# A change to a kernel

A Trainium2 kernel in Tile for eight cores. Each change is traced through the code before it is run; then its result is given, and at the end why.

## The inputs

From the reference program:

~~~python
kernel_name = 'mk_macaron_d1_jaxref_r4_9fc58e'
_drawn_inputs = setup_float32
def setup_float32(seed: int=0):
    np.random.seed(seed)
    _w = jnp.asarray
    def _L0_attn_setup():
        import math
        import jax, jax.numpy as jnp
        import numpy as np
        N_HEAD = 16
        X_INT = -100.0
        Y_INT = 1.0
        POWER = 2
        DIVISOR = 1000.0
        def polymax(x):
            m = Y_INT / X_INT
            lin_cond = (x >= X_INT) & (x <= 0)
            x_lin = jnp.where(lin_cond, x, 0.0)
            lin = jnp.where(lin_cond, m * x_lin + Y_INT, 0.0)
            pos_cond = x > 0
            x_pos = jnp.where(pos_cond, x, 0.0)
            poly = jnp.where(pos_cond, x_pos ** POWER + Y_INT, 0.0)
            return (poly + lin) / DIVISOR
        key = jax.random.key(0)
        k1, k2, k3 = jax.random.split(key, 3)
        B, T, C = (2, 512, 256)
        x = jax.random.normal(k1, (B, T, C), dtype=jnp.float32)
        W_attn = jax.random.normal(k2, (C, 3 * C), dtype=jnp.float32) * (1.0 / math.sqrt(C))
        W_proj = jax.random.normal(k3, (C, C), dtype=jnp.float32) * (1.0 / math.sqrt(C))
        return {'x': x, 'W_attn': W_attn, 'W_proj': W_proj}
    _L0_attn_in = _L0_attn_setup()
    def _L0_ffn_setup():
        import jax, jax.numpy as jnp
        import numpy as np
        key = jax.random.key(0)
        k1, k2, k3, k4, k5 = jax.random.split(key, 5)
        d_in, d_out, r = (256, 256, 32)
        x = jax.random.normal(k1, (8, 2048, d_in), dtype=jnp.float32)
        W = jax.random.normal(k2, (d_out, d_in), dtype=jnp.float32) * (1.0 / np.sqrt(d_in))
        b = jax.random.normal(k3, (d_out,), dtype=jnp.float32) * 0.01
        V_r = jax.random.normal(k4, (d_in, r), dtype=jnp.float32) * (1.0 / np.sqrt(d_in))
        C = jax.random.normal(k5, (d_out, r), dtype=jnp.float32) * (1.0 / np.sqrt(r))
        return {'x': x, 'W': W, 'b': b, 'V_r': V_r, 'C': C}
    _L0_ffn_in = _L0_ffn_setup()
    _d = {'L0_attn_x': _L0_attn_in['x'], 'L0_attn_W_attn': _L0_attn_in['W_attn'], 'L0_attn_W_proj': _L0_attn_in['W_proj'], 'L0_ffn_W': _L0_ffn_in['W'], 'L0_ffn_b': _L0_ffn_in['b'], 'L0_ffn_V_r': _L0_ffn_in['V_r'], 'L0_ffn_C': _L0_ffn_in['C']}
    _x0 = _d['L0_attn_x']
    _d['L0_attn_x'] = jax.random.normal(jax.random.fold_in(jax.random.key(0), 1), (4, 2048, 256), dtype=_x0.dtype)
    del _x0
    return _d
def setup_float32(seed=0):
    import zlib
    import numpy as np
    out = dict(_drawn_inputs(seed))
    spreads = {}
    factors = {'L0_ffn_b': 6.456}
    for name, (base, spread) in spreads.items():
        noise = np.random.default_rng([zlib.crc32(name.encode()), seed]).standard_normal(out[name].shape)
        drawn = base * np.exp(spread * noise) if base else spread * noise
        out[name] = jnp.asarray(drawn.astype(out[name].dtype))
    for name, factor in factors.items():
        out[name] = (out[name] * factor).astype(out[name].dtype)
    return out
def setup_inputs():
    return {k: jnp.asarray(v).astype(jnp.bfloat16) for k, v in setup_float32(0).items()}
~~~

## The kernel

This version passes the check below.

~~~python
import concourse.bass as bass
from concourse import mybir
BF = mybir.dt.bfloat16
F32 = mybir.dt.float32
ALU = mybir.AluOpType
AF = mybir.ActivationFunctionType
ET = mybir.EngineType
P = 128
H = 64
NCH = 8
EPS = 1e-5
GROUPS = [list(range(8))]
QS = 25.0
def input_shard_spec():
    return {"L0_attn_x": (("core_a", "core_b"), None, None)}
def kernel(tc, ins, outs):
    nc = tc.nc
    with tc.sbuf_pool(name="const", bufs=1) as cp:
        bufs = dict(
            ev=[cp.tile([P, 8, 512], BF, name=f"ev{g}") for g in range(4)],
            every=[cp.tile([P, 8, 256], BF, name=f"every{c}") for c in range(NCH)],
        )
        with tc.collective(replica_groups=GROUPS, sems=12,
                           shared_outs=[t[:] for t in bufs["ev"] + bufs["every"]]) as cc:
            body(tc, nc, ins, outs, cp, bufs, cc)
def body(tc, nc, ins, outs, cp, bufs, cc):
    x_in = ins["L0_attn_x"]
    w_attn = ins["L0_attn_W_attn"]
    w_proj = ins["L0_attn_W_proj"]
    w_ffn = ins["L0_ffn_W"]
    b_ffn = ins["L0_ffn_b"]
    v_r = ins["L0_ffn_V_r"]
    c_r = ins["L0_ffn_C"]
    out = outs[0]
    nc.scalar.preload_act_table_set("sqrt_and_others")
    w_sb = cp.tile([P, 2, 256], BF, name="w_sb")
    nc.sync.dma_start(out=w_sb[:], in_=w_ffn[:, :].rearrange("(a p) d -> p a d", p=P))
    vr_sb = cp.tile([P, 2, 32], BF, name="vr_sb")
    nc.sync.dma_start(out=vr_sb[:], in_=v_r[:, :].rearrange("(a p) r -> p a r", p=P))
    pid = nc.sync.partition_id()
    half = pid % 2
    peer = nc.s_assert_within(pid + 1 - 2 * half, 0, 7)
    xv = x_in[:, :, :].rearrange("b (c four p) d -> (b four) p c d", four=4, p=H)
    x_own = cp.tile([P, NCH, 256], BF, name="x_own")
    for g in range(4):
        s = slice(2 * g, 2 * g + 2)
        nc.sync.dma_start(out=x_own[0:H, s, :], in_=xv[bass.ds(half, 1), :, s, :].rearrange("o p c d -> (o p) c d"))
        nc.sync.dma_start(out=x_own[H:P, s, :], in_=xv[bass.ds(3 - half, 1), :, s, :].rearrange("o p c d -> (o p) c d"))
    c_sb = cp.tile([P, 2, 32], BF, name="c_sb")
    nc.scalar.dma_start(out=c_sb[:], in_=c_r[:, :].rearrange("(a p) r -> p a r", p=P))
    b_sb = cp.tile([1, 256], BF, name="b_sb")
    nc.scalar.dma_start(out=b_sb[:], in_=b_ffn[:].rearrange("(o d) -> o d", o=1))
    wkv = cp.tile([P, 2, 512], BF, name="wkv")
    nc.scalar.dma_start(out=wkv[:], in_=w_attn[:, 256:768].rearrange("(a p) d -> p a d", p=P))
    wq_raw = cp.tile([P, 2, 256], BF, name="wq_raw")
    nc.scalar.dma_start(out=wq_raw[:], in_=w_attn[:, 0:256].rearrange("(a p) d -> p a d", p=P))
    ident = cp.tile([P, P], BF, name="ident")
    ones_row = cp.tile([1, P], BF, name="ones_row")
    eps_t = cp.tile([P, 1], F32, name="eps_t")
    gtab = cp.tile([P, 2], F32, name="gtab")
    gate = cp.tile([P, 1], F32, name="gate")
    wp = cp.tile([P, 4, 256], BF, name="wp")
    wq = cp.tile([P, 2, 4, P], BF, name="wq")
    wk = cp.tile([P, 2, 4, P], BF, name="wk")
    aug = cp.tile([P, 4], F32, name="aug")
    aug1 = cp.tile([P, 1], F32, name="aug1")
    bdm = cp.tile([P, 4], F32, name="bdm")
    mlo = cp.tile([P, 1], F32, name="mlo")
    mhi = cp.tile([P, 1], F32, name="mhi")
    glo = cp.tile([P, 1], F32, name="glo")
    ghi = cp.tile([P, 1], F32, name="ghi")
    cmask = cp.tile([P, 2, 4, H], F32, name="cmask")
    nmask = cp.tile([P, 2, 4, H], F32, name="nmask")
    kT = cp.tile([P, 4, 16, P], BF, name="kT")
    qT = cp.tile([P, 4, NCH, P], BF, name="qT")
    kn = cp.tile([P, 4, 16, 32], BF, name="kn")
    vn = cp.tile([P, 16, 256], BF, name="vn")
    x1o = cp.tile([P, NCH, 256], BF, name="x1o")
    sbd = cp.tile([P, NCH, 2, 4, 4, 32], BF, name="sbd")
    U = cp.tile([P, 16, 4, 16], F32, name="U")
    weff = cp.tile([P, 2, 256], BF, name="weff")
    bh = cp.tile([1, 256], BF, name="bh")
    xT1 = [cp.tile([P, 2, 256], BF, name=f"xh2T{g}") for g in range(4)]
    XT = [cp.tile([P, 2, 2, 2, P], BF, name=f"XT{g}") for g in range(4)]
    load = {"act": 0.0, "dve": 0.0, "pool": 0.0}
    with tc.manual_schedule(engines={ET.PE, ET.Activation, ET.DVE, ET.Pool}):
        nc.gpsimd.memset(ident[:].bitcast(F32), 0.0)
        nc.gpsimd.affine_select(out=ident[:], in_=ident[:], pattern=[[-1, P]], compare_op=ALU.not_equal,
                                fill=1.0, base=0, channel_multiplier=1)
        nc.vector.memset(gtab[:, 0:1], 0.0)
        nc.vector.memset(gtab[:, 1:2], 1.0)
        nc.sync.dma_start(out=gate[:], in_=gtab[:, bass.ds(half, 1)])
        nc.vector.memset(eps_t[:], EPS)
        nc.vector.memset(ones_row[:], 1.0)
        nc.vector.memset(mlo[:], 0.0)
        nc.vector.memset(mlo[0:H, :], 1.0)
        nc.vector.memset(wp[:].bitcast(F32), 0.0)
        for hh in range(4):
            nc.sync.dma_start(
                out=wp[32 * hh : 32 * hh + 16, :, :],
                in_=w_proj[:, :].rearrange("(hg hh e) d -> hh e hg d", hg=4, hh=4)[hh],
            )
        nc.vector.memset(wq[:].bitcast(F32), 0.0)
        nc.vector.memset(wk[:].bitcast(F32), 0.0)
        nc.vector.memset(U[:, 0], 0.0)
        def consts_pool():
            nc.gpsimd.memset(aug[:], 0.0)
            nc.gpsimd.affine_select(out=aug[:], in_=aug[:], pattern=[[-32, 4]], compare_op=ALU.not_equal,
                                    fill=1.0, base=-16, channel_multiplier=1)
            nc.gpsimd.memset(bdm[:], -1.0)
            nc.gpsimd.affine_select(out=bdm[:], in_=bdm[:], pattern=[[-32, 4]], compare_op=ALU.is_ge,
                                    fill=0.0, base=0, channel_multiplier=1)
            nc.gpsimd.affine_select(out=bdm[:], in_=bdm[:], pattern=[[32, 4]], compare_op=ALU.is_ge,
                                    fill=0.0, base=31, channel_multiplier=-1)
            for a in range(2):
                nc.gpsimd.tensor_scalar(
                    out=wk[:, a].rearrange("p g (h r) -> p g h r", r=32)[:, :, :, 0:16],
                    in0=wkv[:, a, 0:256].rearrange("p (g h r) -> p g h r", g=4, h=4),
                    scalar1=1.0, scalar2=0.0, op0=ALU.mult, op1=ALU.add)
                nc.gpsimd.tensor_scalar(
                    out=wq[:, a].rearrange("p g (h r) -> p g h r", r=32)[:, :, :, 0:16],
                    in0=wq_raw[:, a].rearrange("p (g h r) -> p g h r", g=4, h=4),
                    scalar1=QS, scalar2=0.0, op0=ALU.mult, op1=ALU.add)
        def consts_pool2():
            nc.gpsimd.memset(kn[:].bitcast(F32)[:, :, :, 8:16], 0.0)
            nc.gpsimd.memset(kn[:, :, :, 16:17], 1.0)
            nc.gpsimd.memset(cmask[:], 1.0)
            nc.gpsimd.affine_select(out=cmask[0:H, 0], in_=cmask[0:H, 0], pattern=[[0, 4], [1, H]], compare_op=ALU.is_ge,
                                    fill=0.0, base=0, channel_multiplier=-1)
            nc.gpsimd.affine_select(out=cmask[:, 1], in_=cmask[:, 1], pattern=[[0, 4], [1, H]], compare_op=ALU.is_ge,
                                    fill=0.0, base=H, channel_multiplier=-1)
            nc.gpsimd.memset(sbd[:].bitcast(F32).rearrange("p c w g h r -> p (c w g h) r")[:, :, 8:16], 0.0)
        def rstd_a(pool, mv, n, tag):
            sd = pool.tile([P, n, 1], F32, name=f"sd_{tag}", tag=f"sd_{tag}")
            nc.scalar.activation(sd[:], mv[:, :, 1:2], AF.Sqrt, bias=eps_t[:])
            return sd
        def rstd_b(pool, mv, sd, n, tag):
            rs = pool.tile([P, n, 1], F32, name=f"rs_{tag}", tag=f"rs_{tag}")
            nc.vector.reciprocal(rs[:], sd[:])
            nm = pool.tile([P, n, 1], F32, name=f"nm_{tag}", tag=f"nm_{tag}")
            nc.vector.scalar_tensor_tensor(out=nm[:], in0=mv[:, :, 0:1], scalar=-1.0, in1=rs[:],
                                           op0=ALU.mult, op1=ALU.mult)
            return rs, nm
        kmap = [0, 1, 2, 3]
        def proj_steps(g, psum):
            steps = []
            def kv_step(u, w):
                b = 4 * g + 2 * u + w
                st = {}
                def pe():
                    st["p"] = ps = psum()
                    for k in range(2):
                        nc.tensor.matmul(ps[:], XT[g][:, k, u, w, :], wkv[:, k, :], start=(k == 0), stop=(k == 1))
                def ev():
                    ps = st["p"]
                    nc.scalar.copy(kn[:, 2 * u + w, :, 0:16], ps[:, 0:256].rearrange("p (h r) -> p h r", h=16))
                    if load["act"] + 0.264 < load["dve"] + 0.331:
                        nc.scalar.copy(vn[:, b, :], ps[:, 256:512])
                        load["act"] += 0.264
                    else:
                        nc.vector.tensor_copy(out=vn[:, b, :], in_=ps[:, 256:512])
                        load["dve"] += 0.331
                    load["act"] += 0.264
                return pe, ev
            def k_step(hg):
                st = {}
                def pe():
                    st["p"] = ps = psum()
                    for k in range(2):
                        nc.tensor.matmul(ps[:], wk[:, k, hg, :], XT[g][:, k].rearrange("p c w i -> p (c w i)"),
                                         start=(k == 0), stop=(k == 1))
                def ev():
                    dst = kT[:, hg, 4 * g : 4 * g + 4, :].rearrange("p b i -> p (b i)")
                    if load["act"] + 0.478 < load["dve"] + 0.598:
                        nc.scalar.copy(dst, st["p"][:])
                        load["act"] += 0.478
                    else:
                        nc.vector.tensor_copy(out=dst, in_=st["p"][:])
                        load["dve"] += 0.598
                return pe, ev
            def q_step(hp):
                st = {}
                def pe():
                    st["p"] = ps = psum()
                    for u in range(2):
                        for k in range(2):
                            nc.tensor.matmul(ps[:, 256 * u : 256 * u + 256], wq[:, k, 2 * hp + u, :], xT1[g][:, k, :],
                                             start=(k == 0), stop=(k == 1), skip_group_check=True)
                def ev():
                    qd = qT[:, 2 * hp : 2 * hp + 2, 2 * g : 2 * g + 2, :].rearrange("p u c i -> p u (c i)")
                    qs = st["p"][:].rearrange("p (u i) -> p u i", u=2)
                    if load["act"] + 0.57 < load["dve"] + 0.6:
                        nc.scalar.activation(qd, qs, AF.Identity, bias=aug1[:])
                        load["act"] += 0.57
                    else:
                        nc.vector.tensor_scalar(out=qd, in0=qs, scalar1=aug1[:], scalar2=None, op0=ALU.add)
                        load["dve"] += 0.6
                return pe, ev
            def state_step(u):
                c = 2 * g + u
                st = {}
                def pe():
                    st["p"] = ps = psum()
                    for w in range(2 if c < NCH - 1 else 1):
                        for hg in range(4):
                            for hh in range(4):
                                h = 4 * hg + hh
                                o = w * 64 + hg * 16
                                nc.tensor.matmul(ps[32 * hh : 32 * hh + 32, o : o + 16], kn[:, 2 * u + w, h, :],
                                                 vn[:, 2 * c + w, 16 * h : 16 * h + 16], start=True, stop=True,
                                                 skip_group_check=True)
                def ev():
                    sp = st["p"][:, 0:128].rearrange("p (w g r) -> p w g r", w=2, g=4)
                    for w in range(2 if c < NCH - 1 else 1):
                        b = 2 * c + w
                        nc.vector.tensor_tensor(out=U[:, b + 1], in0=sp[:, w], in1=U[:, b], op=ALU.add)
                    nc.gpsimd.tensor_tensor(
                        sbd[:, c].rearrange("p w g h r -> p (w g) h r")[:, :, :, 0:16],
                        U[:, 2 * c : 2 * c + 2].rearrange("p w g r -> p (w g) r").unsqueeze(2).to_broadcast([P, 8, 4, 16]),
                        bdm[:].unsqueeze(1).unsqueeze(3).to_broadcast([P, 8, 4, 16]), ALU.mult)
                    load["dve"] += 0.27
                    load["pool"] += 1.0
                return pe, ev
            for u in range(2):
                for w in range(2):
                    steps.append(kv_step(u, w))
            steps += [k_step(hg) for hg in range(4)]
            steps += [q_step(0), q_step(1), state_step(0), state_step(1)]
            return steps
        with tc.sbuf_pool(name="small", bufs=2) as small:
            with tc.sbuf_pool(name="p1", bufs=4) as wp1, tc.psum_pool(name="ps1", bufs=2) as ps1:
                T = [dict() for _ in range(NCH)]
                mv1 = {}
                sd1 = {}
                rn1 = {}
                def weights():
                    nc.scalar.mul(bh[:], b_sb[:], 0.5)
                    rt = ps1.tile([P, 512], BF, name="rt", tag="T")
                    vrT = cp.tile([32, 512], BF, name="vrT")
                    for a in range(2):
                        nc.tensor.transpose(rt[0:32, a * P : a * P + P], vr_sb[:, a, :], ident[:])
                        nc.tensor.transpose(rt[0:32, 256 + a * P : 256 + a * P + P], c_sb[:, a, :], ident[:])
                    nc.scalar.copy(vrT[:], rt[0:32, :])
                    for k in range(2):
                        wps = ps1.tile([P, 256], F32, name="wps", tag="X", bufs=3)
                        for ob in range(2):
                            nc.tensor.matmul(wps[:, ob * P : ob * P + P], w_sb[:, ob, k * P : k * P + P], ident[:],
                                             start=(ob == 0), stop=False, skip_group_check=True)
                        nc.tensor.matmul(wps[:], vrT[:, k * P : k * P + P], vrT[:, 256:512], start=False, stop=True,
                                         skip_group_check=True)
                        nc.scalar.mul(weff[:, k, :], wps[:], 0.5)
                def bn1(t):
                    g = t // 2
                    if t % 2 == 0:
                        mv1[g] = wp1.tile([P, 2, 2], F32, name="mv1")
                    st = wp1.tile([P, 6], F32, name="st")
                    nc.vector.bn_stats(st[:], x_own[:, t, :])
                    nc.vector.bn_aggr(mv1[g][:, t % 2, :], st[:])
                    if t % 2 == 1:
                        sd1[g] = rstd_a(wp1, mv1[g], 2, "a")
                def xh(t):
                    g = t // 2
                    if t % 2 == 0:
                        rn1[g] = rstd_b(wp1, mv1[g], sd1[g], 2, "a")
                    rs, nm = rn1[g]
                    T[t]["xh"] = x = wp1.tile([P, 256], BF, name="xh")
                    nc.gpsimd.tensor_scalar(out=x[:], in0=x_own[:, t, :], scalar1=rs[:, t % 2], scalar2=nm[:, t % 2],
                                            op0=ALU.mult, op1=ALU.add)
                def peA(t):
                    T[t]["X"] = X = ps1.tile([P, 256], F32, name="X", tag="X", bufs=3)
                    nc.tensor.matmul(X[:], ident[:], x_own[:, t, :], start=True, stop=False, skip_group_check=True)
                    nc.tensor.matmul(X[:], ones_row[:], bh[:], start=False, stop=False, skip_group_check=True)
                    Tt = ps1.tile([P, 2, P], BF, name="Tt", tag="T")
                    for k in range(2):
                        nc.tensor.transpose(Tt[:, k, :], T[t]["xh"][:, k * P : k * P + P], ident[:])
                    T[t]["xT"] = xT = wp1.tile([P, 2, P], BF, name="xT")
                    nc.scalar.copy(xT[:], Tt[:])
                def peB(t):
                    X, xT = T[t]["X"], T[t]["xT"]
                    for k in range(2):
                        nc.tensor.matmul(X[:], xT[:, k, :], weff[:, k, :], start=False, stop=(k == 1), skip_group_check=True)
                    nc.scalar.copy(x1o[:, t, :], X[:])
                def bn2(t):
                    st = wp1.tile([P, 6], F32, name="st2")
                    nc.vector.bn_stats(st[:], x1o[:, t, :])
                    T[t]["mv"] = mv = wp1.tile([P, 1, 2], F32, name="mv2")
                    nc.vector.bn_aggr(mv[:, 0, :], st[:])
                    T[t]["sd"] = rstd_a(wp1, mv, 1, "b")
                def xh2(t):
                    rs, nm = rstd_b(wp1, T[t]["mv"], T[t]["sd"], 1, "b")
                    T[t]["xh2"] = x = wp1.tile([P, 256], BF, name="xh2")
                    nc.vector.tensor_scalar(out=x[:], in0=x1o[:, t, :], scalar1=rs[:, 0], scalar2=nm[:, 0],
                                            op0=ALU.mult, op1=ALU.add)
                def peC(t):
                    g = t // 2
                    Tt = ps1.tile([P, 2, P], BF, name="T2", tag="T")
                    for k in range(2):
                        nc.tensor.transpose(Tt[:, k, :], T[t]["xh2"][:, k * P : k * P + P], ident[:])
                    nc.scalar.copy(xT1[g][:, :, (t % 2) * P : (t % 2) * P + P], Tt[:])
                    if t % 2 == 1:
                        send(g)
                def place(g, src, who):
                    for w in range(2):
                        o = H * (w ^ who)
                        nc.sync.dma_start(
                            out=XT[g][:, :, :, w, o : o + H].rearrange("p k c i -> p (k c) i"),
                            in_=src.rearrange("p (kc w i) -> p kc w i", kc=4, w=2)[:, :, w, :])
                def send(g):
                    ev = bufs["ev"][g]
                    inc = cc.remote_dma_broadcast_einops(ev[:], xT1[g][:].rearrange("p k i -> p (k i)"),
                                                         remote_sem=cc.sems[g], repeat="R p f -> S p R f")
                    cc.wait_inc(cc.sems[g], inc, acquire=[ev[:]])
                    place(g, xT1[g][:].rearrange("p k i -> p (k i)"), 0)
                    place(g, ev[:, bass.ds(peer, 1), :].rearrange("p o f -> p (o f)"), 1)
                def ps_proj():
                    return ps1.tile([P, 512], F32, name="pq", tag="Q", bufs=3)
                weights()
                stages = [(0, bn1), (3, xh), (4, peA), (5, peB), (6, bn2), (7, xh2), (8, peC)]
                projq = []
                for k in range(NCH + 9):
                    if k == 1:
                        consts_pool()
                    if k == 3:
                        nc.vector.tensor_reduce(out=aug1[:], in_=aug[:], axis=mybir.AxisListType.X, op=ALU.max)
                        nc.vector.scalar_tensor_tensor(out=bdm[:], in0=aug[:], scalar=1.0001e4, in1=bdm[:],
                                                       op0=ALU.mult, op1=ALU.add)
                        nc.vector.tensor_scalar(out=bdm[:], in0=bdm[:], scalar1=1e4, scalar2=None, op0=ALU.min)
                        nc.vector.tensor_scalar(out=mhi[:], in0=mlo[:], scalar1=-1.0, scalar2=1.0, op0=ALU.mult, op1=ALU.add)
                        nc.vector.scalar_tensor_tensor(out=glo[:], in0=mhi[:], scalar=gate[:], in1=mlo[:],
                                                       op0=ALU.mult, op1=ALU.add)
                        nc.vector.tensor_tensor(out=ghi[:], in0=mlo[:], in1=gate[:], op=ALU.mult)
                        nc.vector.tensor_scalar(out=ghi[:], in0=ghi[:], scalar1=-1.0, scalar2=1.0, op0=ALU.mult, op1=ALU.add)
                    if k == 9:
                        consts_pool2()
                        nc.vector.tensor_scalar(out=cmask[:, 0], in0=cmask[:, 0], scalar1=glo[:], scalar2=None, op0=ALU.mult)
                        nc.vector.tensor_scalar(out=cmask[:, 1], in0=cmask[:, 1], scalar1=ghi[:], scalar2=None, op0=ALU.mult)
                        nc.vector.tensor_scalar(out=nmask[:], in0=cmask[:], scalar1=-1.0, scalar2=None, op0=ALU.mult)
                    for lag, fn in reversed(stages):
                        if 0 <= k - lag < NCH:
                            fn(k - lag)
                for g in range(2):
                    steps = proj_steps(g, ps_proj)
                    prev = None
                    for pe, ev in steps:
                        pe()
                        if prev:
                            prev()
                        prev = ev
                    prev()
            load.update(act=0.0, dve=0.0, pool=0.0)
            with tc.sbuf_pool(name="at", bufs=8) as at, tc.sbuf_pool(name="ep", bufs=2) as ep, \
                    tc.psum_pool(name="psA", bufs=3) as psA, \
                    tc.psum_pool(name="psY", bufs=1) as psY, tc.psum_pool(name="psG", bufs=1) as psG:
                slots = []
                for c in range(NCH):
                    mk = lambda kind, b, t: dict(c=c, kind=kind, b=b, t=t)
                    seq = []
                    F = list(range(4 * c // 2))
                    if not F:
                        seq += [[mk("dd", 0, 0), mk("a", 0, 1)], [mk("a", 0, 0), mk("dd", 0, 1)]]
                    else:
                        seq += [[mk("full", F[0], 0), mk("full", F[0], 1)],
                                [mk("dd", 2 * c, 0), mk("full", F[1], 1)],
                                [mk("a", 2 * c, 0), mk("a", 2 * c, 1)],
                                [mk("full", F[1], 0), mk("dd", 2 * c, 1)]]
                        seq += [[mk("full", b, 0), mk("full", b, 1)] for b in F[2:]]
                    for i, s in enumerate(seq):
                        slots.append(dict(c=c, items=s, first=(i == 0), last=(i == len(seq) - 1)))
                ys = {}
                chains = []
                front = []
                proj = []
                for g in (2, 3):
                    proj += proj_steps(g, lambda: psG.tile([P, 512], F32, name="pg", tag="g"))
                def score_ops(I):
                    c, b, t, kind, sc = I["c"], I["b"], I["t"], I["kind"], I["sc"]
                    ops = []
                    for hg in range(4):
                        for u in range(2):
                            ps = slice(32 * (2 * t + u), 32 * (2 * t + u) + 32)
                            if kind == "full":
                                ops.append((sc[:, u, hg * P : hg * P + P], kT[ps, hg, b, :], qT[ps, hg, c, :]))
                            elif kind == "a":
                                ops.append((sc[:, u, hg * H : hg * H + H], kT[ps, hg, b, :], qT[ps, hg, c, H:P]))
                    if kind == "dd":
                        for hg in range(4):
                            for w in range(2):
                                for u in range(2):
                                    ps = slice(32 * (2 * t + u), 32 * (2 * t + u) + 32)
                                    o = w * 256 + hg * H
                                    ops.append((sc[:, u, o : o + H], kT[ps, hg, b + w, :], qT[ps, hg, c, w * H : w * H + H]))
                    return ops
                def merge(l0, l1, k):
                    res = []
                    i = j = 0
                    while i < len(l0) or j < len(l1):
                        res += l0[i : i + k] + l1[j : j + k]
                        i += k
                        j += k
                    return res
                def do_scores(n):
                    for I in slots[n]["items"]:
                        I["r"] = at.tile([P, 2, 512], BF, name="r")
                        if I["kind"] == "dd":
                            I["lm"] = at.tile([P, 2, 512], BF, name="lm", tag="lm", bufs=2)
                        I["sc"] = psA.tile([P, 2, 512], F32, name="sc")
                    for o, l, r in merge(*[score_ops(I) for I in slots[n]["items"]], 2):
                        nc.tensor.matmul(o, l, r, start=True, stop=True, skip_group_check=True)
                def relu(dst, src, n):
                    a, d = 0.051 + n * 0.000833, 0.065 + n * 0.00104
                    if load["act"] + a <= load["dve"] + d:
                        load["act"] += a
                        nc.scalar.activation(dst, src, AF.Relu)
                    else:
                        load["dve"] += d
                        nc.vector.tensor_scalar(out=dst, in0=src, scalar1=0.0, scalar2=None, op0=ALU.max)
                mb = cmask[:].rearrange("p w g i -> p (w g i)").unsqueeze(1).to_broadcast([P, 2, 512])
                nb = nmask[:].rearrange("p w g i -> p (w g i)").unsqueeze(1).to_broadcast([P, 2, 512])
                def do_evac(n):
                    items = slots[n]["items"]
                    for I in items:
                        if I["kind"] == "dd":
                            load["dve"] += 2.27
                    for I in items:
                        kind, r, sc = I["kind"], I["r"], I["sc"]
                        if kind == "full":
                            relu(r[:], sc[:], 1024)
                        elif kind == "a":
                            relu(r[:, :, 0:256], sc[:, :, 0:256], 512)
                        else:
                            nc.vector.scalar_tensor_tensor(out=r[:], in0=sc[:], scalar=0.0, in1=mb, op0=ALU.max, op1=ALU.mult)
                            nc.vector.scalar_tensor_tensor(out=I["lm"][:], in0=sc[:], scalar=-1e4, in1=nb,
                                                           op0=ALU.add, op1=ALU.mult)
                def do_square(n):
                    for I in slots[n]["items"]:
                        r = I["r"]
                        I["r2"] = r2 = at.tile([P, 2, 512], BF, name="r2")
                        w = 256 if I["kind"] == "a" else 512
                        f = w / 512
                        np_ = 0
                        if load["pool"] + 1.107 * f <= load["dve"] + 0.6 * f:
                            load["pool"] += 1.107 * f
                            np_ = 1
                            nc.gpsimd.tensor_tensor(r2[:, 0, 0:w], r[:, 0, 0:w], r[:, 0, 0:w], ALU.mult)
                        load["dve"] += 0.07 + 0.267 * f * (2 - np_)
                        nc.vector.tensor_tensor(r2[:, np_:2, 0:w], r[:, np_:2, 0:w], r[:, np_:2, 0:w], ALU.mult)
                def av_ops(I):
                    b, t, kind, r, r2 = I["b"], I["t"], I["kind"], I["r"], I["r2"]
                    passes = [r, r2] if kind != "dd" else [r, I["lm"], r2]
                    units = {"full": [(b, 0, 0, P)], "a": [(b, 0, H, P)], "dd": [(b, 0, 0, H), (b + 1, 256, H, P)]}[kind]
                    ops = []
                    for rr in passes:
                        for vb, c0, y0, y1 in units:
                            n = y1 - y0
                            for hg in range(4):
                                for u in range(2):
                                    hh = 2 * t + u
                                    h = 4 * hg + hh
                                    ops.append((hh, hg, y0, y1, vn[:, vb, 16 * h : 16 * h + 16],
                                                rr[:, u, c0 + hg * n : c0 + hg * n + n]))
                    return ops
                def do_av(n):
                    S = slots[n]
                    c = S["c"]
                    if S["first"]:
                        y = psY.tile([P, 4, P], F32, name="y")
                        ys[c] = y
                        for w in range(2):
                            for hg in range(4):
                                nc.tensor.matmul(y[:, hg, w * H : w * H + H],
                                                 sbd[:, c, w, hg].rearrange("p h r -> p (h r)"),
                                                 qT[:, hg, c, w * H : w * H + H],
                                                 start=(hg == 0 and w == 0), stop=False, skip_group_check=True)
                    y = ys[c]
                    for hh, hg, y0, y1, l, r in merge(*[av_ops(I) for I in S["items"]], 2):
                        nc.tensor.matmul(y[32 * hh : 32 * hh + 16, hg, y0:y1], l, r, start=False, stop=False,
                                         skip_group_check=True)
                    if S["last"]:
                        yT = ep.tile([P, 4, P], BF, name="yT")
                        nc.scalar.mul(yT[:], y[:], 1e-7)
                        load["act"] += 0.48
                        chains.append([n + 4, phase3(c, yT)])
                def phase3(c, yT):
                    st = {}
                    def x_pe():
                        X = psG.tile([P, 512], F32, name="X3", tag="g")
                        st["X"] = X
                        nc.tensor.matmul(X[:, 0:256], ident[:], x1o[:, c, :], start=True, stop=False, skip_group_check=True)
                        for hg in range(4):
                            nc.tensor.matmul(X[:, 0:256], yT[:, hg, :], wp[:, hg, :], start=False, stop=(hg == 3),
                                             skip_group_check=True)
                    def x_ev():
                        st["x2"] = x2 = ep.tile([P, 256], F32, name="x2")
                        nc.scalar.copy(x2[:], st["X"][:, 0:256])
                        st3 = ep.tile([P, 6], F32, name="st3")
                        nc.vector.bn_stats(st3[:], st["X"][:, 0:256])
                        st["mv"] = mv3 = ep.tile([P, 1, 2], F32, name="mv3")
                        nc.vector.bn_aggr(mv3[:, 0, :], st3[:])
                        load["act"] += 0.27
                        load["dve"] += 0.45
                    def sq():
                        st["sd"] = rstd_a(ep, st["mv"], 1, "c")
                        load["act"] += 0.19
                    def xh3():
                        rs3, nm3 = rstd_b(ep, st["mv"], st["sd"], 1, "c")
                        st["xh"] = x = ep.tile([P, 256], BF, name="xh3")
                        nc.vector.tensor_scalar(out=x[:], in0=st["x2"][:], scalar1=rs3[:, 0], scalar2=nm3[:, 0],
                                                op0=ALU.mult, op1=ALU.add)
                        load["dve"] += 0.5
                    def t_pe():
                        st["T"] = Tt = psG.tile([P, 2, P], BF, name="T3", tag="g")
                        for k in range(2):
                            nc.tensor.transpose(Tt[:, k, :], st["xh"][:, k * P : k * P + P], ident[:])
                    def t_ev():
                        st["xT"] = xT = ep.tile([P, 2, P], BF, name="xT3")
                        nc.scalar.copy(xT[:], st["T"][:])
                        load["act"] += 0.27
                    def f_pe():
                        st["F"] = F = psG.tile([P, 512], F32, name="F3", tag="g")
                        nc.tensor.matmul(F[:, 0:256], ones_row[:], bh[:], start=True, stop=False, skip_group_check=True)
                        for k in range(2):
                            nc.tensor.matmul(F[:, 0:256], st["xT"][:, k, :], weff[:, k, :], start=False, stop=(k == 1),
                                             skip_group_check=True)
                    def f_ev():
                        st["o"] = o_t = ep.tile([P, 256], BF, name="o_t", bufs=4)
                        nc.vector.tensor_tensor(out=o_t[:], in0=st["F"][:, 0:256], in1=st["x2"][:], op=ALU.add)
                        load["dve"] += 0.33
                    def send():
                        every = bufs["every"][c]
                        sem = cc.sems[4 + c]
                        inc = cc.remote_dma_broadcast_einops(every[:], st["o"][:], remote_sem=sem, repeat="R p f -> S p R f")
                        cc.wait_inc(sem, inc, acquire=[every[:]])
                        ov = out[:, :, :].rearrange("b (c four p) d -> c four p b d", four=4, p=H)
                        ev = every[:].rearrange("p (b two) d -> p b two d", two=2)
                        for w in range(2):
                            for two in range(2):
                                q = two if w == 0 else 3 - two
                                nc.sync.dma_start(out=ov[c, q], in_=ev[H * w : H * w + H, :, two, :])
                    return [("pe", x_pe, x_ev, 2), ("ew", sq, None, 1), ("ew", xh3, None, 2), ("pe", t_pe, t_ev, 3),
                            ("pe", f_pe, f_ev, 2), ("ew", send, None, 0)]
                def slot(n):
                    for fn in front:
                        fn()
                    front.clear()
                    pes = []
                    for ch in chains:
                        if ch[0] > n and n < N + 2:
                            continue
                        kind, fn, ev, gap = ch[1][0]
                        if kind == "pe":
                            if pes:
                                continue
                            pes.append(fn)
                            front.append(ev)
                        else:
                            fn()
                        ch[1].pop(0)
                        ch[0] = n + gap
                    chains[:] = [ch for ch in chains if ch[1]]
                    if not pes and proj:
                        pe, ev = proj.pop(0)
                        pes.append(pe)
                        front.append(ev)
                    if n < N:
                        do_scores(n)
                        do_evac(n)
                    for fn in pes:
                        fn()
                    if 1 <= n <= N:
                        do_square(n - 1)
                    if 2 <= n <= N + 1:
                        do_av(n - 2)
                N = len(slots)
                n = 0
                while n < N + 2 or chains or front:
                    slot(n)
                    n += 1
~~~

## The check

Each version is built for the chip and then run in the instruction-level simulator with its race detector on. The run must end, and the outputs must be finite and agree with the reference within bounds. A version can fail by a data race, a semaphore race, a deadlock, NaN or inf, wrong values, a read of memory that it has not written, or a refusal by the build. The simulator fills memory that was never written with NaN and refuses most reads of bytes that still belong to an earlier tile. Tile gives a tile its slot at its first write; tiles of one tag take their slots in the order in which the code first writes them, while other ready work may be reordered; a deadlock over slots is found when the kernel is built.

## Change 1, to the kernel above

~~~diff
--- before.py
+++ after.py
@@ -32,11 +32,10 @@
     v_r = ins["L0_ffn_V_r"]
     c_r = ins["L0_ffn_C"]
     out = outs[0]
-    nc.scalar.preload_act_table_set("sqrt_and_others")
     w_sb = cp.tile([P, 2, 256], BF, name="w_sb")
-    nc.sync.dma_start(out=w_sb[:], in_=w_ffn[:, :].rearrange("(a p) d -> p a d", p=P))
+    nc.scalar.dma_start(out=w_sb[:], in_=w_ffn[:, :].rearrange("(a p) d -> p a d", p=P))
     vr_sb = cp.tile([P, 2, 32], BF, name="vr_sb")
-    nc.sync.dma_start(out=vr_sb[:], in_=v_r[:, :].rearrange("(a p) r -> p a r", p=P))
+    nc.scalar.dma_start(out=vr_sb[:], in_=v_r[:, :].rearrange("(a p) r -> p a r", p=P))
     pid = nc.sync.partition_id()
     half = pid % 2
     peer = nc.s_assert_within(pid + 1 - 2 * half, 0, 7)
@@ -54,6 +53,7 @@
     nc.scalar.dma_start(out=wkv[:], in_=w_attn[:, 256:768].rearrange("(a p) d -> p a d", p=P))
     wq_raw = cp.tile([P, 2, 256], BF, name="wq_raw")
     nc.scalar.dma_start(out=wq_raw[:], in_=w_attn[:, 0:256].rearrange("(a p) d -> p a d", p=P))
+    nc.scalar.preload_act_table_set("sqrt_and_others")
     ident = cp.tile([P, P], BF, name="ident")
     ones_row = cp.tile([1, P], BF, name="ones_row")
     eps_t = cp.tile([P, 1], F32, name="eps_t")
@@ -153,14 +153,15 @@
                         nc.tensor.matmul(ps[:], XT[g][:, k, u, w, :], wkv[:, k, :], start=(k == 0), stop=(k == 1))
                 def ev():
                     ps = st["p"]
-                    nc.scalar.copy(kn[:, 2 * u + w, :, 0:16], ps[:, 0:256].rearrange("p (h r) -> p h r", h=16))
-                    if load["act"] + 0.264 < load["dve"] + 0.331:
+                    kd, ks = kn[:, 2 * u + w, :, 0:16], ps[:, 0:256].rearrange("p (h r) -> p h r", h=16)
+                    if load["act"] + 0.53 < load["dve"] + 0.66:
+                        nc.scalar.copy(kd, ks)
                         nc.scalar.copy(vn[:, b, :], ps[:, 256:512])
-                        load["act"] += 0.264
+                        load["act"] += 0.53
                     else:
+                        nc.vector.tensor_copy(out=kd, in_=ks)
                         nc.vector.tensor_copy(out=vn[:, b, :], in_=ps[:, 256:512])
-                        load["dve"] += 0.331
-                    load["act"] += 0.264
+                        load["dve"] += 0.66
                 return pe, ev
             def k_step(hg):
                 st = {}
@@ -315,8 +316,7 @@
                 def ps_proj():
                     return ps1.tile([P, 512], F32, name="pq", tag="Q", bufs=3)
                 weights()
-                stages = [(0, bn1), (3, xh), (4, peA), (5, peB), (6, bn2), (7, xh2), (8, peC)]
-                projq = []
+                stages = [(4, peA), (8, peC), (5, peB), (7, xh2), (6, bn2), (0, bn1), (3, xh)]
                 for k in range(NCH + 9):
                     if k == 1:
                         consts_pool()
@@ -325,20 +325,20 @@
                         nc.vector.scalar_tensor_tensor(out=bdm[:], in0=aug[:], scalar=1.0001e4, in1=bdm[:],
                                                        op0=ALU.mult, op1=ALU.add)
                         nc.vector.tensor_scalar(out=bdm[:], in0=bdm[:], scalar1=1e4, scalar2=None, op0=ALU.min)
+                    if k == 9:
+                        consts_pool2()
                         nc.vector.tensor_scalar(out=mhi[:], in0=mlo[:], scalar1=-1.0, scalar2=1.0, op0=ALU.mult, op1=ALU.add)
                         nc.vector.scalar_tensor_tensor(out=glo[:], in0=mhi[:], scalar=gate[:], in1=mlo[:],
                                                        op0=ALU.mult, op1=ALU.add)
                         nc.vector.tensor_tensor(out=ghi[:], in0=mlo[:], in1=gate[:], op=ALU.mult)
                         nc.vector.tensor_scalar(out=ghi[:], in0=ghi[:], scalar1=-1.0, scalar2=1.0, op0=ALU.mult, op1=ALU.add)
-                    if k == 9:
-                        consts_pool2()
                         nc.vector.tensor_scalar(out=cmask[:, 0], in0=cmask[:, 0], scalar1=glo[:], scalar2=None, op0=ALU.mult)
                         nc.vector.tensor_scalar(out=cmask[:, 1], in0=cmask[:, 1], scalar1=ghi[:], scalar2=None, op0=ALU.mult)
                         nc.vector.tensor_scalar(out=nmask[:], in0=cmask[:], scalar1=-1.0, scalar2=None, op0=ALU.mult)
-                    for lag, fn in reversed(stages):
+                    for lag, fn in stages:
                         if 0 <= k - lag < NCH:
                             fn(k - lag)
-                for g in range(2):
+                for g in range(1):
                     steps = proj_steps(g, ps_proj)
                     prev = None
                     for pe, ev in steps:
@@ -370,8 +370,9 @@
                 chains = []
                 front = []
                 proj = []
-                for g in (2, 3):
-                    proj += proj_steps(g, lambda: psG.tile([P, 512], F32, name="pg", tag="g"))
+                for g in (1, 2, 3):
+                    proj += [(a, b, g) for a, b in proj_steps(g, lambda: psG.tile([P, 512], F32, name="pg", tag="g"))]
+                need = {g: min(i for i, S in enumerate(slots) if S["c"] == 2 * g) for g in (1, 2, 3)}
                 def score_ops(I):
                     c, b, t, kind, sc = I["c"], I["b"], I["t"], I["kind"], I["sc"]
                     ops = []
@@ -400,7 +401,7 @@
                     return res
                 def do_scores(n):
                     for I in slots[n]["items"]:
-                        I["r"] = at.tile([P, 2, 512], BF, name="r")
+                        I["r"] = at.tile([P, 2, 512], BF, name="r", bufs=10)
                         if I["kind"] == "dd":
                             I["lm"] = at.tile([P, 2, 512], BF, name="lm", tag="lm", bufs=2)
                         I["sc"] = psA.tile([P, 2, 512], F32, name="sc")
@@ -479,7 +480,7 @@
                         yT = ep.tile([P, 4, P], BF, name="yT")
                         nc.scalar.mul(yT[:], y[:], 1e-7)
                         load["act"] += 0.48
-                        chains.append([n + 4, phase3(c, yT)])
+                        chains.append([max(n + LAG + 2, 8), phase3(c, yT)])
                 def phase3(c, yT):
                     st = {}
                     def x_pe():
@@ -543,8 +544,12 @@
                         fn()
                     front.clear()
                     pes = []
+                    if proj and any(sum(1 for e in proj if e[2] <= g) >= need[g] - n - 1 for g in {e[2] for e in proj}):
+                        pe, ev, _ = proj.pop(0)
+                        pes.append(pe)
+                        front.append(ev)
                     for ch in chains:
-                        if ch[0] > n and n < N + 2:
+                        if ch[0] > n and n < N + LAG:
                             continue
                         kind, fn, ev, gap = ch[1][0]
                         if kind == "pe":
@@ -558,7 +563,7 @@
                         ch[0] = n + gap
                     chains[:] = [ch for ch in chains if ch[1]]
                     if not pes and proj:
-                        pe, ev = proj.pop(0)
+                        pe, ev, _ = proj.pop(0)
                         pes.append(pe)
                         front.append(ev)
                     if n < N:
@@ -568,10 +573,16 @@
                         fn()
                     if 1 <= n <= N:
                         do_square(n - 1)
-                    if 2 <= n <= N + 1:
-                        do_av(n - 2)
+                    if LAG <= n <= N + LAG - 1:
+                        do_av(n - LAG)
+                    if n < 7 and len(pes) == 1 and front and proj:
+                        front.pop(0)()
+                        pe, ev, _ = proj.pop(0)
+                        pe()
+                        front.append(ev)
                 N = len(slots)
+                LAG = 3
                 n = 0
-                while n < N + 2 or chains or front:
+                while n < N + LAG or chains or front:
                     slot(n)
                     n += 1
~~~

### Trace

1. The hunks, in order.
- `w_sb` and `vr_sb` loads move from the sync to the scalar queue; `preload_act_table_set` moves after the scalar loads.
- `kv_step.ev`: both evacuations (`kn`, `vn`) go to one engine, chosen by `load`.
- `stages` is reordered and no longer reversed; `projq` goes.
- `mhi`, `glo` and `ghi` move from trip k=3 to k=9.
- `for g in range(1)`: only group 0 is projected in the first phase, through `ps1`.
- `proj` now holds groups 1, 2 and 3 as triples on `psG` tag "g"; `need` is new.
- `r` gets `bufs=10`.
- The chain start becomes `max(n + LAG + 2, 8)`.
- A forced `proj` pop is placed before the chain loop.
- `do_av` lags by `LAG` = 3; a second `proj` step runs in slots 0 to 6; the loop end follows `LAG`.

2. Loads and table preload. Each tile keeps its name, its load stands before `weights()`, and Tile tracks the dependence. The Trainium skill's DMA page allows plain DMAs issued from ACT. This closes.

3. `kv_step.ev`. `nc.vector.tensor_copy(out=kd, in_=ks)` reads fp32 PSUM and writes bf16 SBUF, which the PSUM page permits for VectorE. The shapes are [P,16,16] on both sides. `kn` is shared by the groups; group g's `state_step` precedes group g+1's `kv_step` in the list, so the write-after-read is tracked. This closes.

4. Stage order, trip k=8: `peA(4)`, `peC(0)`, `peB(3)`, `xh2(1)`, `bn2(2)`, `xh(5)`. Each needs something from an earlier trip: `xh(4)` at k=7, `xh2(0)` at k=7, `peA(3)` at k=7, `bn2(1)` at k=7, `peB(2)` at k=7. `xh(5)` uses `rn1[2]`, made by `xh(4)` at k=7 from `sd1[2]`, made by `bn1(5)` at k=5. At most two `X` tiles are live out of 3, and each "T" tile is copied out in its own stage. `xh(0)` at k=3 follows `bn1(1)` at k=1. This closes.

5. Masks. `glo` and `ghi` are read by the `cmask` multiplications in the same k==9 block, after their writes; `mlo` and `gate` are older. This closes.

6. Slot map. Chunk 0 has 2 slots and chunk c ≥ 1 has 4 + (2c−2) = 2c+2. The starts are 0, 2, 6, 12, 20, 30, 42, 56, with N = 72. Hence `need` = {1: 6, 2: 20, 3: 42}. Each group has 4 kv + 4 k + 2 q + 2 state = 12 steps, 36 in all.

7. Does group 1 arrive in time? Slots 0 to 5 each pop two steps, with `front.pop(0)()` between them, so the single "g" buffer is evacuated before its next write. All 12 steps are emitted by slot 5, and the last `ev` comes at the start of slot 6, before `do_scores(6)`. No chain can be ready before slot 8, so the popped `front` entry is a projection's. This closes.

8. Does `lm` with `bufs=2` survive lag 3? The dd slots are 0, 1, 3, 5, 7, 9 and so on. The third `lm` is written in `do_evac(3)` and reuses slot 0's buffer, whose reader `do_av(0)` is emitted later in slot 3. DVE waits there. On PE, `do_scores(3)` needs `sc` tiles evacuated in slots 1 and 2, the projection `pe` needs a "g" evacuation already emitted, and `do_av(0)` needs `r`, `r2` and `lm` from earlier slots. PE can therefore reach `do_av(0)` without that DVE write, and the wait ends. The fourth, in slot 5, needs `do_av(1)` of slot 4. `r` holds 8 live tiles of 10; `r2` holds 6 of 8. This closes.

9. Can forced pops starve chains until `ep` (`bufs=2`) runs out? The lines are `pes.append(pe)` before the loop, then `if kind == "pe": if pes: continue`. Chain 0 is appended in slot 4 with start 8; chain 1 in slot 8 with start 10; chain 2 (last slot 11) in slot 14 with start 16.
- Slot 6 pops two group-2 steps, slot 7 one: 9 remain.
- Slot 8: 9 >= 11 is false; chain 0 runs `x_pe`, next at 10.
- Slot 9: `x_ev` of chunk 0 writes the first `x2`; 9 >= 10 is false; the idle pop leaves 8.
- Slot 10: 8 >= 9 is false; chain 0 `sq`; chain 1 `x_pe`, next at 12.
- Slot 11: `x_ev` of chunk 1 writes the second `x2`; 8 >= 8 is true, so a pop is forced; chain 0 `xh3`, next at 13.
- Slots 12 to 18: 7 >= 7 down to 1 >= 1, forced every time. Chain 1 runs `sq` at 12 and `xh3` at 13 (next at 15). Chain 0's `t_pe`, ready at 13, is skipped in each slot, as are chain 1's from 15 and chain 2's `x_pe` from 16.

10. After the drain. Slot 19: group 2 is gone and group 3 gives 12 >= 22, false. Chain 0 runs `t_pe`, next at 22. Slot 20: chain 1 runs `t_pe`, next at 23. Slot 21: chains 0 and 1 are not yet due, so chain 2 takes the free PE position with `x_pe`, allocating `X3` in tag "g". Slot 22 begins with chunk 2's `x_ev`; only then comes chunk 0's `f_pe`.

11. What does that `x_ev` need? `st["x2"] = x2 = ep.tile([P, 256], F32, name="x2")` is the third tile of that tag with two buffers. The first is still to be read by chunk 0's `f_ev` (`in1=st["x2"][:]`), emitted in slot 23; the second by chunk 1's `f_ev`, later still. So `nc.scalar.copy(x2[:], ...)` waits for chunk 0's `f_ev`. That needs `F3`, in the one "g" buffer, which `X3` of chunk 2 holds until this same copy has read it. Hence copy → `f_ev` → `F3` → release of `X3` → copy: a cycle.

12. Could reordering break it? `tc.manual_schedule` names PE, Activation, DVE and Pool, and tiles of one tag are first written in code order, so `F3` cannot precede `X3`. In the version before the change chains were examined before any `proj` pop, so projections never held back a ready chain.

13. Remaining places: `yT` of chunk 2 in slot 14 reuses chunk 0's buffer, last read in slot 8, so it closes. The loop end, `N + LAG`, matches the last `do_av`.

14. The only fault found is the slot cycle at slot 22, which depends on code order alone and not on timing. The forecast is a deadlock over `x2` and the "g" PSUM buffer, found when the kernel is built.

Verdict before the run: it deadlocks (chance of passing: 4 in 100).

### Result

The version deadlocked.

~~~text
concourse.bass_interp.DeadlockException: Deadlock detected!
Tile x2_2609 (needed by I-2610, InstTensorCopy from kernel.py::495) is waiting for a slot of tag 'x2' (without tag= or offset=, a tile's tag is its name) of pool 'ep' (bufs=2); all of that tag's slots are held by x2_1492, x2_1682.
Tile F3_2637 (needed by I-2638, InstMatmult from kernel.py::521) is waiting for a slot of tag 'g' of pool 'psG' (bufs=1); all of that tag's slots are held by X3_2565.
If the tiles on a line above must be live at the same time, raise bufs= for their tag or give some of them another tag.
Core 0, ins I-2612, InstBNStats from kernel.py::497 deadlocked waiting for instruction I-2610, InstTensorCopy from kernel.py::495 to complete in instruction I-2612
Core 0, ins I-2614, InstBNStatsAggregate from kernel.py::499 deadlocked waiting for instruction I-2612, InstBNStats from kernel.py::497 to complete in instruction I-2614
Core 0, ins I-2635, InstActivation from kernel.py::414 deadlocked waiting for instruction I-2610, InstTensorCopy from kernel.py::495 to start in instruction I-2635
Core 0, ins I-2636, InstActivation from kernel.py::414 deadlocked waiting for instruction I-2635, InstActivation from kernel.py::414 to start in instruction I-2636
Core 0, ins I-2639, InstMatmult from kernel.py::523 deadlocked waiting for instruction I-2638, InstMatmult from kernel.py::521 to start in instruction I-2639
Core 0, ins I-2640, InstMatmult from kernel.py::523 deadlocked waiting for instruction I-2639, InstMatmult from kernel.py::523 to start in instruction I-2640
Core 0, ins I-2643, InstTensorTensor from kernel.py::447 deadlocked waiting for instruction I-2614, InstBNStatsAggregate from kernel.py::499 to start in instruction I-2643
Core 0, ins I-2646, InstTensorTensor from kernel.py::447 deadlocked waiting for instruction I-2643, InstTensorTensor from kernel.py::447 to start in instruction I-2646
[cut]
~~~

## Trying a fix

Steps 9 to 11 found this. I-2610 is chunk 2's copy into x2_2609, with x2_1492 and x2_1682 belonging to chunks 0 and 1; I-2638 is chunk 0's F3_2637, blocked by chunk 2's X3_2565. Urgent projections must no longer displace due chain steps.

~~~diff
--- before.py
+++ after.py
@@ -545,8 +545,4 @@
                     front.clear()
                     pes = []
-                    if proj and any(sum(1 for e in proj if e[2] <= g) >= need[g] - n - 1 for g in {e[2] for e in proj}):
-                        pe, ev, _ = proj.pop(0)
-                        pes.append(pe)
-                        front.append(ev)
                     for ch in chains:
                         if ch[0] > n and n < N + LAG:
@@ -576,5 +572,6 @@
                     if LAG <= n <= N + LAG - 1:
                         do_av(n - LAG)
-                    if n < 7 and len(pes) == 1 and front and proj:
+                    if len(pes) == 1 and front and proj and (n < 7 or any(
+                            sum(1 for e in proj if e[2] <= g) >= need[g] - n - 1 for g in {e[2] for e in proj})):
                         front.pop(0)()
                         pe, ev, _ = proj.pop(0)
~~~

Chunk 0's `f_pe` now comes in slot 16, before chunk 2's `x_pe` in slot 17, so two `x2` buffers suffice. Urgent projections follow the chain's evacuation in slots 13 and 15 to 18; group 2 is fully issued by 18, before its need at 20. No tile or byte is added. The risk is a value or race fault that the build deadlock hid, which the recount does not show. Chance of passing: 90 in 100.

The patched version passed the check.

The patched version passed, so the closed cycle is gone and no fault hidden behind it showed; it was not run on a chip. The patch cures the fault by letting due chain steps go first. It gives up the urgent projections' first claim on the slot and, in slots that add one, leaving the chain's evacuation to the next slot. Both hunks ran together, and `x2` still relies on its two buffers.

## Why change 1 failed

The rule that decides is that a slot stays held until its tile's last use and that tiles of one tag are first written in code order; the code order comes from the check's text, and the message names the tiles that hold the slots. The two `x2` buffers and the one "g" buffer also stood in the kernel before the change. There the chains were examined before any `proj` pop, so a ready chain step was not displaced by a projection.

On a chip. The build stops while the instructions are being ordered, so no program exists and nothing reaches a chip.

The trace in hindsight. The forecast was right, and by the reported cause. Steps 9 to 11 decided it, and they hold: the recount of the forced pops and the message agree with them. The slot starts, the 36 projection steps, the `need` values and the live `r` and `r2` tiles recount the same. The patched version keeps the rest of the change, so its pass settles for the simulator the reordered `stages`, the later masks and the `lm` pair under a lag of 3.

To carry over. When a change lets other work take a pipeline's engine position ahead of ready stages, replay the slots and count how many items are between the first write and last read of each small tag. Then check whether a newer item can hold a single PSUM buffer that an older item needs to free its tile.
